# A change to a kernel

A Trainium2 kernel in raw Bass. Each change is traced through the code before it is run; then its result is given, and at the end why.

## The inputs

From the reference program:

~~~python
kernel_name = 'mk_metaformer_d2_conv_nchw128_r2_4f5443'
~~~

The reference program's inputs, by name, type and shape:

~~~text
x: float32 [16, 64, 36, 100]
L0_conv_w_d: float32 [64, 64, 1, 9]
L0_conv_w_u: float32 [64, 64, 1, 9]
L0_conv_w_r: float32 [64, 64, 9, 1]
L0_conv_w_l: float32 [64, 64, 9, 1]
L0_ffn_gate_w: float32 [32, 64]
L0_ffn_gate_b: float32 [32]
L0_ffn_weight1: float32 [32, 65, 256]
L0_ffn_weight2: float32 [32, 257, 64]
L1_conv_w_d: float32 [64, 64, 1, 9]
L1_conv_w_u: float32 [64, 64, 1, 9]
L1_conv_w_r: float32 [64, 64, 9, 1]
L1_conv_w_l: float32 [64, 64, 9, 1]
L1_ffn_W: float32 [64, 64]
L1_ffn_V: float32 [64, 64]
L1_ffn_gamma: float32 [64]
L1_ffn_beta: float32 [64]
~~~

## The kernel

This version passes the check below. Parts that the changes do not touch are left out, as marked.

~~~python
import concourse.bass as bass
from concourse import mybir
from contextlib import ExitStack
B, C, H, W = 16, 64, 36, 100
HB = B // 2
S = H * W
HP, WP = H // 2, W // 2
SLOT = S // 2
HALF = (HB + 1) * SLOT
KT = 9
OFFS = (0, -2, -1, 1, 2)
NO = len(OFFS)
CH_ROWS = 4
CH = CH_ROWS * W
NCH = H // CH_ROWS
RING = 3
E, D1, HID, D2, TOPK = 32, C + 1, 256, 257, 8
NG = 4
TC = 120
NTC = S // TC
SEG = 30
BODY = 4
EPS_C, EPS_T, EPS_BN = 1e-6, 1e-5, 1e-5
def metaformer(nc, x, conv_w, gate_w, gate_b, weight1, weight2, rnn_w, rnn_v, gamma, beta, out, t_dram, x1_dram, x2_dram):
    fp32 = mybir.dt.float32
    ALU = mybir.AluOpType
    ACT = mybir.ActivationFunctionType
    ds = bass.ds
    with ExitStack() as ctx:
        def sb(name, shape):
            return ctx.enter_context(nc.sbuf_tensor(name, shape, fp32))
        def sem(name):
            return ctx.enter_context(nc.semaphore(name))
        img = sb("img", [128, 2 * HALF])
        xl = sb("xl", [128, 2 * S])
        ring = sb("ring", [128, RING * CH])
        sq = sb("sq", [128, 2 * CH])
        rstd = sb("rstd", [128, 2 * CH])
        taps = sb("taps", [128, 4 * NO * 128])
        tt = sb("tt", [TC, 2 * 384])
        pooled = sb("pooled", [D1, B * E])
        ident = sb("ident", [128, 128])
        centre = sb("centre", [128, 128])
        average = sb("average", [128, 128])
        gate = sb("gate", [128, 2 * 128])
        gbias = sb("gbias", [128, 1])
        top8 = sb("top8", [128, TOPK])
        stat = sb("stat", [128, 8])
        lhg = sb("lhg", [128, 2 * 128])
        graw = sb("graw", [E, C])
        vt = sb("vt", [64, 64])
        wraw_r = sb("wraw_r", [64, 128])
        wbd = sb("wbd", [128, 128])
        gb = sb("gb", [64, 2])
        bns = sb("bns", [128, NG * 2 * NCH * 6])
        bnm = sb("bnm", [128, 16])
        brow = sb("brow", [1, 64])
        fold = sb("fold", [128, 128])
        warm = sb("warm", [1, 1])
        eps = sb("eps", [128, 5])
        ones = sb("ones", [1, SEG * B])
        PS = [ctx.enter_context(nc.psum_tensor(f"ps{i}", [128, 512], fp32)) for i in range(8)]
        def half(buf, h):
            return buf[h * 64:(h + 1) * 64]
        wraw = xl[:, 0:2 * C * KT]
        wt = xl[0:64, 2 * C * KT:2 * C * KT + 2 * KT * 128].rearrange("p (a k s o) -> p a k s o", a=2, k=KT, s=2)
        lh = xl[:, S:S + 2 * NG * 128]
        hidden = xl[:, S + 1024:S + 2048]
        outt = xl[0:64, S + 2048:S + 2560]
        yb = xl[0:64, 0:BODY * SEG * B].rearrange("p (s b t) -> p s b t", s=BODY, b=B)
        x2b = xl[0:64, 1920:3840].rearrange("p (b t) -> p b t", b=B)
        ob = xl[0:64, 3840:5760].rearrange("p (b t) -> p b t", b=B)
        wsc = [xl[:, 5760 + h * 64:5824 + h * 64] for h in range(2)]
        wrow = xl[0:64, 5888:5952]
        slots = img[:, :].rearrange("p (z b t) -> p z b t", z=2, b=HB + 1)
        def w1_at(e):
            z, b = [(0, 1), (0, 3), (0, 5), (0, 7), (0, 8)][e // 7]
            return slots[0:D1, z, b, (e % 7) * HID:(e % 7 + 1) * HID]
        def w2_at(c, e):
            return slots[:, 1, 1 + 2 * (2 * c + e // 16), (e % 16) * C:(e % 16 + 1) * C]
        def b2_at(e, n=1):
            if e < 16:
                return slots[0:1, 1, 8, e * C:(e + n) * C]
            return xl[0:1, S + 2560 + (e - 16) * C:S + 2560 + (e - 16 + n) * C]
        setup_dma, consts, gate_t, gate_ready = sem("setup_dma"), sem("consts"), sem("gate_t"), sem("gate_ready")
        centre_ready = sem("centre_ready")
        wdma, wtr, wcp, taps_ready = ([sem(f"{n}{l}") for l in range(2)] for n in ("wdma", "wtr", "wcp", "taps_ready"))
        class Norm:
            def __init__(self, n):
                self.loaded = [sem(f"{n}_loaded{r}") for r in range(RING)]
                self.stored = [sem(f"{n}_stored{r}") for r in range(RING)]
                self.copied = sem(f"{n}_copied")
                self.summed = sem(f"{n}_summed")
                self.centred = sem(f"{n}_centred")
                self.squared = sem(f"{n}_squared")
                self.var = sem(f"{n}_var")
                self.std = sem(f"{n}_std")
                self.rstd = sem(f"{n}_rstd")
                self.normed = sem(f"{n}_normed")
                self.mixed = sem(f"{n}_mixed")
                self.taken = sem(f"{n}_taken")
        ln = [Norm(f"ln{i}") for i in range(4)]
# ... lines 103 to 107 left out
        prob_saved = sem("prob_saved")
        transposed, pool_mm, pool_read = sem("transposed"), sem("pool_mm"), sem("pool_read")
        tt_ready = [sem(f"tt_ready{j}") for j in range(2)]
        ew_dma, hid_mm, hid_act, eo_mm, outt_ready, lh_zero, lh_tr, lh_ready, lhg_ready = (
            sem(n) for n in ("ew_dma", "hid_mm", "hid_act", "eo_mm", "outt_ready", "lh_zero", "lh_tr", "lh_ready", "lhg_ready"))
        rdma, rnn_t, rnn_w_ready, bn_pe, bn_dve, bn_step, rnn_ready = (
            sem(n) for n in ("rdma", "rnn_t", "rnn_w_ready", "bn_pe", "bn_dve", "bn_step", "rnn_ready"))
# ... lines 115 to 117 left out
        step_mm, step_y, seg_done, x2_in, added, out_st = (
            sem(n) for n in ("step_mm", "step_y", "seg_done", "x2_in", "added", "out_st"))
        STEPS = [H - 1, H - 2, W - 1, W - 2]
        LINES0 = [1, H, 2 * H - 1, 2 * H + W - 2]
        STEPS0 = [0, H - 1, 2 * H - 3, 2 * H + W - 4]
        LINES = 2 * H + 2 * W - 4
        assert LINES == LINES0[3] + STEPS[3]
        def nat(t):
            v = t if len(t.shape) == 3 else t.rearrange("b c h w -> b c (h w)")
            return [v[h * HB:(h + 1) * HB].rearrange("b c t -> c b t") for h in range(2)]
        def nat_all(t):
            return t.rearrange("b c t -> c b t")
        def rows_view(p, h):
            return img[p[0]:p[1], h * HALF:(h + 1) * HALF].rearrange("p (b r j) -> p b r j", r=H, j=WP)
        def cols_view(p, h):
            return img[p[0]:p[1], h * HALF:(h + 1) * HALF].rearrange("p (b r j) -> p b r j", r=W, j=HP)
        LOW, HIGH, ALL = (0, 64), (64, 128), (0, 128)
        SIDE = (LOW, HIGH)
# ... lines 136 to 141 left out
        SRC = [nat(x), nat(x), nat(t_dram), nat(x1_dram)]
        DST = [None, nat(t_dram), nat(x1_dram), nat(x2_dram)]
        EPS = [EPS_C, EPS_T, EPS_C, EPS_T]
        N2 = 2 * NCH
        PER = N2 // RING
        def unit(i, g, v):
            return 2 * g + v if i != 2 else g * -2 + (HB - 1 - v)
        def token_pieces(k):
            a, b = k * CH, (k + 1) * CH
            if b <= SLOT:
                return [(0, 0, a, CH)]
            if a >= SLOT:
                return [(0, 1, a - SLOT, CH)]
            return [(0, 0, a, SLOT - a), (SLOT - a, 1, 0, b - SLOT)]
        def slot_tokens(z, b, a, m):
            return slots[:, z, ds(b, 1), a:a + m].rearrange("p b t -> p (b t)")
        def whole(b):
            return slots[:, :, ds(b, 1), :].rearrange("p z b t -> p z (b t)")
        spare = slots[:, :, HB, :]
        def own(eng):
            eng.sem_inc(passed, 1)
        NIT = S // (BODY * SEG)
        HIT = NIT // 2
# ... lines 165 to 196 left out
        def sp_taps(sp, l):
            for q in range(4):
                sp.dma_start(half(wraw, q % 2)[:, (q // 2) * C * KT:(q // 2 + 1) * C * KT],
                             conv_w[4 * l + q].rearrange("o i a b -> o (i a b)")).then_inc(wdma[l], 16)
        @block.sync
        def _(sp):
            sp.dma_start(graw[:, :], gate_w).then_inc(setup_dma, 16)
            for q in range(4):
                sp.dma_start(gbias[q * E:(q + 1) * E, :], gate_b.rearrange("(e a) -> e a", a=1)).then_inc(setup_dma, 16)
            sp_taps(sp, 0)
            sp.dma_start(wraw_r[:, 0:64], rnn_w).then_inc(rdma, 16)
            sp.dma_start(wraw_r[:, 64:128], rnn_v).then_inc(rdma, 16)
            sp.dma_start(gb[:, 0:1], gamma.rearrange("(e a) -> e a", a=1)).then_inc(rdma, 16)
            sp.dma_start(gb[:, 1:2], beta.rearrange("(e a) -> e a", a=1)).then_inc(rdma, 16)
            sp_norm(sp, 0)
            sp_norm(sp, 1)
            sp.wait_ge(pool_read, NG)
            sp.wait_ge(prob_saved, NG)
            for e0 in range(0, E, 7):
                n = min(7, E - e0)
                z, b = [(0, 1), (0, 3), (0, 5), (0, 7), (0, 8)][e0 // 7]
                sp.dma_start(slots[0:D1, z, b, 0:n * HID].rearrange("p (e h) -> p e h", e=n),
                             weight1[e0:e0 + n].rearrange("e d h -> d e h")).then_inc(ew_dma, 16)
            for c in range(2):
                for e0 in (0, 16):
                    sp.dma_start(slots[:, 1, 1 + 2 * (2 * c + e0 // 16), 0:16 * C].rearrange("p (e o) -> p e o", e=16),
                                 weight2[e0:e0 + 16, c * 128:(c + 1) * 128, :].rearrange("e p o -> p e o")).then_inc(ew_dma, 16)
            for e0 in (0, 16):
                sp.dma_start(b2_at(e0, 16).rearrange("p (e o) -> p e o", e=16),
                             weight2[e0:e0 + 16, HID:D2, :].rearrange("e p o -> p e o")).then_inc(ew_dma, 16)
            sp_taps(sp, 1)
            sp_norm(sp, 2)
            sp_norm(sp, 3)
            sp.wait_ge(rnn_ready, 1)
            with sp.Fori(0, NIT) as i:
                sp.dma_start(x2b, nat_all(x2_dram)[:, :, ds(i * (BODY * SEG), BODY * SEG)]).then_inc(x2_in, 16)
                sp.wait_ge(added, i * BODY + 2 * BODY)
                sp.dma_start(nat_all(out.rearrange("b c h w -> b c (h w)"))[:, :, ds(i * (BODY * SEG), BODY * SEG)],
                             ob).then_inc(out_st, 16)
            sp.wait_ge(out_st, 16 * (NIT + 1))
        @block.gpsimd
        def _(pool):
            done = [0]
            def alone(ins):
                done[0] += 1
                ins.then_inc(pool_done, 1)
                pool.wait_ge(pool_done, done[0])
            for buf, value in ((ident, 0.0), (average, 0.0), (fold, 0.0), (gate, 0.0), (wbd, 0.0), (taps, 0.0), (ones, 1.0),
                               (pooled, 1.0)):
                alone(pool.memset(buf[:, :], value))
            for n, value in enumerate(EPS + [EPS_BN]):
                alone(pool.memset(eps[:, n:n + 1], value))
            for h in range(2):
                alone(pool.memset(half(average, h)[:, h * 64:(h + 1) * 64], 1.0 / C))
            for base in (0, 64, -64):
                alone(pool.affine_select(out=fold[:, :], in_=fold[:, :], compare_op=ALU.not_equal, fill=0.5, base=base,
                                         pattern=[[-1, 128]], channel_multiplier=1))
            pool.affine_select(out=ident[:, :], in_=ident[:, :], compare_op=ALU.not_equal, fill=1.0, base=0,
                               pattern=[[-1, 128]], channel_multiplier=1).then_inc(consts, 1)
            with pool.Fori(0, NG) as g:
                pool.wait_ge(prob_ready, g + 1)
                own(pool)
                pool.tensor_copy(whole(2 * g), spare).then_inc(prob_saved, 1)
            pool.wait_ge(pool_read, NG)
            pool.wait_ge(prob_saved, NG)
            pool.memset(lh, 0.0).then_inc(lh_zero, 1)
            pool.wait_ge(lh_ready, 1)
            pool.tensor_copy(lhg[:, :], lh[:, (NG - 1) * 256:NG * 256]).then_inc(lhg_ready, 1)
            with pool.Fori(0, NG - 1) as g:
                pool.wait_ge(ln[2].summed, g * N2 + N2)
                own(pool)
                pool.tensor_copy(lhg[:, :], lh[:, ds(g * -256 + (NG - 2) * 256, 256)]).then_inc(lhg_ready, 1)
        def pe_taps(pe, l):
            pe.wait_ge(wdma[l], 64)
            wk = wraw.rearrange("p (a i k) -> p a k i", a=2, k=KT)
            for a in range(2):
                for k in range(KT):
                    if a == 1 and k % 4 == 0:
                        pe.wait_ge(wcp[l], k // 4 + 1)
                    last = pe.transpose(PS[4 + k // 4][0:64, (k % 4) * 128:(k % 4 + 1) * 128], wk[:, a, k, :], ident[:, :])
                    if k % 4 == 3 or k == KT - 1:
                        last.then_inc(wtr[l], 1)
        def pe_norm(pe, i, before=None, after=None, ending=None):
            st = ln[i]
            with pe.Fori(0, NG) as g:
                for n in range(N2 + 2):
                    if n < N2:
                        r = n % RING
                        if before:
                            before(g, n)
                        if i == 0:
                            pe.wait_ge(st.loaded[r], 32 * (g * PER + (n // RING + 1)))
                        else:
                            pe.wait_ge(st.summed, g * N2 + (n + 1))
                        if n >= RING:
                            pe.wait_ge(st.normed, g * N2 + (n - RING + 1))
                        pe.matmul(PS[r][:, 0:CH], centre[:, :], ring[:, r * CH:(r + 1) * CH], start=True, stop=True
                                  ).then_inc(st.centred, 1)
                    if 1 <= n <= N2:
                        m = n - 1
                        pe.wait_ge(st.squared, g * N2 + (m + 1))
                        if m >= 2:
                            pe.wait_ge(st.std, g * N2 + (m - 1))
                        pe.matmul(PS[3 + m % 2][:, 0:CH], average[:, :], sq[:, (m % 2) * CH:(m % 2 + 1) * CH],
                                  start=True, stop=True).then_inc(st.var, 1)
                    if n >= 2 and after:
                        after(g, n - 2)
                pe.wait_ge(st.normed, g * N2 + N2)
                if ending:
                    ending(g)
                own(pe)
# ... lines 308 to 332 left out
        def pooling(pe, g):
            pe.wait_ge(prob_ready, g + 1)
            for c in range(NTC + 1):
# ... lines 336 to 344 left out
                if c >= 1:
# ... lines 346 to 351 left out
                    last.then_inc(pool_mm, 1)
            pe.wait_ge(pool_read, g + 1)
        def mixture(pe, g, n):
            v, k = n // NCH, n % NCH
# ... lines 356 to 363 left out
        def rnn_input(pe, g, n):
            v, k = n // NCH, n % NCH
            if n >= 2:
                pe.wait_ge(ln[3].taken, g * N2 + (n - 1))
            pe.wait_ge(ln[3].normed, g * N2 + (n + 1))
            for o, z, a, m in token_pieces(k):
                last = pe.matmul(PS[5 + n % 2][:, o:o + m], wbd[:, :], slot_tokens(z, 2 * g + v, a, m), start=True, stop=True)
            last.then_inc(ln[3].mixed, 1)
        def fill_bias(pe, bank, c0, w, first):
            pe.matmul(PS[bank][0:64, c0:c0 + w], brow[:, :], ones[:, c0:c0 + w], start=first, stop=False,
                      skip_group_check=True)
        def fill_input(pe, bank, h, z, t0, c0, w, last):
            acc = PS[bank][0:64, 0:SEG * B].rearrange("p (t b) -> p b t", b=B)
            tok = slots[:, ds(z, 1), 0:HB, ds(t0 + c0, w)].rearrange("p z b t -> p (z b) t")
            pe.matmul(acc[:, h * HB:(h + 1) * HB, c0:c0 + w], wsc[h], tok, start=False, stop=last, skip_group_check=True)
        @block.tensor
        def _(pe):
            pe.wait_ge(consts, 1)
# ... lines 382 to 388 left out
            pe_taps(pe, 0)
            pe.wait_ge(wcp[0], 6)
            pe.wait_ge(centre_ready, 1)
            pe_norm(pe, 0)
            pe.wait_ge(taps_ready[0], 1)
            for k in range(4):
                pe_sweep(pe, 0, k)
# ... lines 396 to 420 left out
            pe_norm(pe, 2, before=lambda g, n: mixture(pe, g, n))
            pe.wait_ge(taps_ready[1], 1)
            for k in range(4):
                pe_sweep(pe, 1, k)
            pe.wait_ge(rnn_w_ready, 1)
            pe_norm(pe, 3, after=lambda g, n: rnn_input(pe, g, n))
            pe.wait_ge(bn_dve, 1)
            pe.matmul(PS[7][:, 0:1], fold[:, :], bnm[:, 0:1], start=True, stop=True).then_inc(bn_pe, 1)
            pe.wait_ge(bn_dve, 2)
            pe.matmul(PS[7][:, 2:3], fold[:, :], bnm[:, 3:4], start=True, stop=True).then_inc(bn_pe, 1)
            pe.wait_ge(bn_dve, 3)
            pe.transpose(PS[7][0:64, 64:128], wrow, ident[0:64, 0:64])
            pe.transpose(PS[7][0:1, 128:192], bnm[0:64, 8:9], ident[0:64, 0:64]).then_inc(bn_pe, 1)
            pe.wait_ge(rnn_ready, 1)
            with pe.Fori(0, 2) as z:
                with pe.Fori(0, HIT) as j:
                    t0 = j * (BODY * SEG)
                    fill_bias(pe, 0, 0, SEG * B, True)
                    for h in range(2):
                        fill_input(pe, 0, h, z, t0, 0, SEG, h == 1)
                    for s in range(BODY):
                        for t in range(SEG):
                            n = s * SEG + t
                            if n == 0:
                                pe.wait_ge(step_y, BODY * SEG)
                                pe.sem_clear(step_y)
                            else:
                                pe.wait_ge(step_y, n)
                            if t == 0:
                                pe.sem_inc(seg_done, 1)
                            prev = yb[:, s, :, t - 1] if t else yb[:, (s - 1) % BODY, :, SEG - 1]
                            pe.matmul(PS[s % 2][0:64, t * B:(t + 1) * B], vt[:, :], prev, start=False, stop=True,
                                      skip_group_check=True).then_inc(step_mm, 1)
                            if s < BODY - 1 and t < 15:
                                if t < 5:
                                    fill_bias(pe, (s + 1) % 2, t * 96, 96, t == 0)
                                else:
                                    h, c = (t - 5) // 5, (t - 5) % 5
                                    fill_input(pe, (s + 1) % 2, h, z, t0 + (s + 1) * SEG, c * 6, 6, t == 14)
            pe.wait_ge(step_y, BODY * SEG)
            pe.sem_inc(seg_done, 1)
        def act_relayout(act, l):
            relayout(act, l, 1, lambda o, a: act.activation(o, a, ACT.Copy))
        def relayout(eng, l, h, move):
            eng.wait_ge(state[l][h], LINES0[2] - 1)
            eng.sem_inc(relaid[l][h], 1)
            with eng.Fori(0, HB) as b:
# ... lines 468 to 474 left out
                last.then_inc(relaid[l][h], 1)
            eng.wait_ge(relaid[l][h], HB + 1)
            eng.sem_inc(state[l][h], 1)
        def act_norm(act, i, copy=False, later=None, ending=None):
            st = ln[i]
            with act.Fori(0, NG) as g:
                def natural(v, piece):
                    h, hp = piece // 2, piece % 2
                    dst = half(xl, h)[:, v * S:(v + 1) * S].rearrange("p (r w) -> p r w", w=W)[:, hp::2, :]
                    src = cols_view(SIDE[hp], h)[:, ds(unit(i, g, v), 1), :, :].rearrange("p b w j -> p j (b w)")
                    ins = act.activation(dst, src, ACT.Copy)
                    if piece == 3:
                        ins.then_inc(st.copied, 1)
                if copy:
                    for piece in range(4):
                        natural(0, piece)
                for n in range(N2 + 1):
                    if n < N2:
                        act.wait_ge(st.centred, g * N2 + (n + 1))
                        if n >= 2:
                            act.wait_ge(st.var, g * N2 + (n - 1))
                        act.activation(sq[:, (n % 2) * CH:(n % 2 + 1) * CH], PS[n % RING][:, 0:CH], ACT.Square
                                       ).then_inc(st.squared, 1)
                    if n >= 1:
                        m = n - 1
                        act.wait_ge(st.var, g * N2 + (m + 1))
                        if m >= 2:
                            act.wait_ge(st.normed, g * N2 + (m - 1))
                        act.activation(rstd[:, (m % 2) * CH:(m % 2 + 1) * CH], PS[3 + m % 2][:, 0:CH], ACT.Sqrt,
                                       bias=eps[:, i:i + 1]).then_inc(st.std, 1)
                    if copy and n in (1, 3, 5, 7):
                        natural(1, n // 2)
                    if later and n < N2:
                        later(g, n)
                if ending:
                    ending(g)
        def take_logits(act, g, k):
            act.wait_ge(ln[1].mixed, g * NCH + (k + 1))
            for o, z, a, m in token_pieces(k):
                last = act.activation(spare[:, z, a:a + m], PS[5 + k % 2][:, o:o + m], ACT.Identity, bias=gbias[:, 0:1])
            last.then_inc(ln[1].taken, 1)
        def route(act, g):
            for k in range(NCH - 2, NCH):
                take_logits(act, g, k)
            act.wait_ge(top_found, g + 1)
            own(act)
            act.activation(whole(2 * g), spare, ACT.Exp, bias=stat[:, 0:1], accum_out=stat[:, 1:2]).then_inc(exp_done, 1)
            act.wait_ge(replaced, g + 1)
            act.activation(spare, spare, ACT.Exp, bias=stat[:, 0:1]).then_inc(exp0_done, 1)
            for c in range(1, NTC, 2):
                take_transposed(act, g, c, lambda o, a: act.activation(o, a, ACT.Copy))
            act.wait_ge(pool_mm, g * NTC + NTC)
            for v in range(2):
                for h in range(2):
                    last = act.activation(pooled[0:C, ds(g * 128 + (2 * v + h) * E, E)],
                                          half(PS[v], h)[:, h * E:(h + 1) * E], ACT.Copy)
            last.then_inc(pool_read, 1)
            act.wait_ge(prob_saved, g + 1)
            own(act)
        def take_transposed(eng, g, c, move):
            eng.wait_ge(transposed, g * NTC + (c + 1))
            if c >= 2:
                eng.wait_ge(pool_mm, g * NTC + (c - 1))
            move(tt[:, (c % 2) * 384:(c % 2 + 1) * 384], PS[5 + c % 2][0:TC, 0:384]).then_inc(tt_ready[c % 2], 1)
        @block.scalar
        def _(act):
            act.wait_ge(setup_dma, 80)
            act.wait_ge(consts, 1)
            act_norm(act, 0)
            act_relayout(act, 0)
            for h in range(2):
                act.wait_ge(state[0][h], LINES)
            act_norm(act, 1, copy=True,
                     later=lambda g, n: take_logits(act, g, n - NCH - 2) if n >= NCH + 2 else None,
                     ending=lambda g: route(act, g))
            for j in range(2):
                act.wait_ge(hid_mm, j + 1)
                act.activation(hidden[:, j * 512:(j + 1) * 512], PS[j][:, :], ACT.Gelu).then_inc(hid_act, 1)
            act_norm(act, 2)
            act_relayout(act, 1)
            for h in range(2):
                act.wait_ge(state[1][h], LINES)
            act_norm(act, 3, copy=True)
            act.wait_ge(bn_pe, 2)
            act.activation(bnm[0:64, 4:5], PS[7][0:64, 2:3], ACT.Sqrt, bias=eps[0:64, 4:5]).then_inc(bn_std, 1)
            act.wait_ge(rnn_ready, 1)
            act.activation(warm[:, :], ones[0:1, 0:1], ACT.Sigmoid)
            with act.Fori(0, NIT) as i:
                for s in range(BODY):
                    act.wait_ge(added, i * BODY + (s + 1))
                    for t in range(SEG):
                        n = s * SEG + t
                        act.wait_ge(step_mm, n + 1)
                        if n == BODY * SEG - 1:
                            act.sem_clear(step_mm)
                        act.activation(yb[:, s, :, t], PS[s % 2][0:64, t * B:(t + 1) * B], ACT.Sigmoid).then_inc(step_y, 1)
        def dve_taps(dve, l):
            for a in range(2):
                for j, (k0, k1) in enumerate(((0, 4), (4, 8), (8, 9))):
                    dve.wait_ge(wtr[l], a * 3 + j + 1)
                    dve.tensor_copy(wt[:, a, k0:k1, :, :],
                                    PS[4 + j][0:64, 0:(k1 - k0) * 128].rearrange("p (k s o) -> p k s o", s=2, o=64)
                                    ).then_inc(wcp[l], 1)
            dve.wait_ge(wcp[l], 6)
            for q in range(4):
                for ip in range(2):
                    for op in range(2):
                        d0, d1 = (-2, 2) if ip == op else (-1, 2) if ip < op else (-2, 1)
                        k0 = 2 * d0 + 4 + ip - op
                        dst = half(taps, ip)[:, q * NO * 128:(q + 1) * NO * 128].rearrange("p (d o c) -> p d o c", d=NO, o=2)
                        last = dve.tensor_copy(dst[:, d0 + 2:d1 + 3, op, :], wt[:, q // 2, k0:k0 + 2 * (d1 - d0) + 1:2, q % 2, :])
            last.then_inc(taps_ready[l], 1)
        def dve_norm(dve, i, later=None, ending=None):
            st = ln[i]
            with dve.Fori(0, NG) as g:
                units = [dve.snap(unit(i, g, v) + 1) for v in range(2)]
                for n in range(N2 + 2):
                    if n < N2 and i > 0:
                        v, k, r = n // NCH, n % NCH, n % RING
                        rc = ring[:, r * CH:(r + 1) * CH]
                        dve.wait_ge(st.loaded[r], 32 * (g * PER + (n // RING + 1)))
                        if i == 2:
                            dve.wait_ge(st.mixed, g * N2 + (n + 1))
                            add = PS[5 + n % 2][:, 0:CH]
                        else:
                            dve.wait_ge(st.copied, g * 2 + (v + 1))
                            add = xl[:, v * S + k * CH:v * S + (k + 1) * CH]
                        dve.tensor_tensor(rc, add, rc, ALU.add).then_inc(st.summed, 1)
                    if 1 <= n <= N2:
                        m = n - 1
                        v, k, r = m // NCH, m % NCH, m % RING
                        dve.wait_ge(st.std, g * N2 + (m + 1))
                        rs = rstd[:, (m % 2) * CH:(m % 2 + 1) * CH]
                        dve.reciprocal(rs, rs).then_inc(st.rstd, 1)
                        dve.wait_ge(st.rstd, g * N2 + (m + 1))
                        if i in (0, 2):
                            for h in range(2):
                                for wp in range(2):
                                    dst = rows_view(SIDE[wp], h)[:, ds(units[v], 1), k * CH_ROWS:(k + 1) * CH_ROWS, :]
                                    pick = (lambda t: half(t, h).rearrange("p (r j e) -> p r j e", j=WP, e=2)[:, :, :, wp])
                                    last = dve.tensor_tensor(dst.rearrange("p b r j -> p (b r) j"), pick(PS[r][:, 0:CH]), pick(rs),
                                                             ALU.mult)
                        elif i == 1:
                            last = dve.tensor_tensor(xl[:, v * S + k * CH:v * S + (k + 1) * CH], PS[r][:, 0:CH], rs, ALU.mult)
                        else:
                            for o, z, a, c in token_pieces(k):
                                last = dve.tensor_tensor(slot_tokens(z, 2 * g + v, a, c), PS[r][:, o:o + c], rs[:, o:o + c], ALU.mult)
                        last.then_inc(st.normed, 1)
                    if n >= 2 and later:
                        later(g, n - 2)
                if ending:
                    ending(g)
        def dve_route(dve, g):
            dve.wait_ge(ln[1].taken, g * NCH + NCH)
            own(dve)
            dve.max(top8[:, :], spare).then_inc(top_max, 1)
            dve.wait_ge(top_max, g + 1)
            dve.tensor_scalar(stat[:, 0:1], top8[:, 0:1], -1.0, None, ALU.mult).then_inc(top_found, 1)
            dve.wait_ge(exp_done, g + 1)
            own(dve)
# ... lines 635 to 638 left out
            dve.wait_ge(prob_diff, g + 1)
            dve.tensor_scalar(spare, spare, stat[:, 2:3], None, ALU.mult).then_inc(prob_ready, 1)
            for c in range(0, NTC, 2):
                take_transposed(dve, g, c, lambda o, a: dve.tensor_copy(o, a))
# ... lines 643 to 652 left out
        def dve_layer(dve, l):
            dve.wait_ge(ln[2 * l].normed, NG * N2)
            for h in range(2):
                dve.sem_inc(state[l][h], 1)
            dve_sweep(dve, l, 0)
            dve_sweep(dve, l, 1)
            relayout(dve, l, 0, lambda o, a: dve.tensor_copy(o, a))
            dve_sweep(dve, l, 2)
            dve_sweep(dve, l, 3)
        def bn_take(dve, g, n):
            dve.wait_ge(ln[3].mixed, g * N2 + (n + 1))
            dve.bn_stats(bns[:, ds(g * (N2 * 6) + n * 6, 6)], PS[5 + n % 2][:, 0:CH]).then_inc(ln[3].taken, 1)
        @block.vector
        def _(dve):
            dve.wait_ge(consts, 1)
            dve.tensor_tensor(centre[:, :], ident[:, :], average[:, :], ALU.subtract).then_inc(centre_ready, 1)
            dve.wait_ge(gate_t, 1)
            for v in range(2):
# ... lines 671 to 674 left out
            dve.wait_ge(rnn_t, 1)
            for h in range(2):
                dve.tensor_copy(half(wbd, h)[:, h * 64:(h + 1) * 64], PS[7][0:64, 64:128])
            dve.tensor_copy(vt[:, :], PS[7][0:64, 128:192]).then_inc(rnn_w_ready, 1)
            dve_taps(dve, 0)
            dve_norm(dve, 0)
            dve_layer(dve, 0)
            dve_norm(dve, 1, ending=lambda g: dve_route(dve, g))
            dve.wait_ge(eo_mm, 1)
            dve.tensor_copy(outt, PS[2][0:64, :]).then_inc(outt_ready, 1)
            dve.wait_ge(lh_zero, 1)
# ... lines 686 to 695 left out
            dve_norm(dve, 3, later=lambda g, n: bn_take(dve, g, n))
            def link(ins, n):
                ins.then_inc(bn_step, 1)
                dve.wait_ge(bn_step, n)
            dve.wait_ge(ln[3].taken, NG * N2)
            dve.bn_aggr(bnm[:, 0:2], bns[:, :]).then_inc(bn_dve, 1)
            dve.wait_ge(bn_pe, 1)
            link(dve.tensor_tensor(bnm[:, 2:3], bnm[:, 0:1], PS[7][:, 0:1], ALU.subtract), 1)
            dve.scalar_tensor_tensor(out=bnm[:, 3:4], in0=bnm[:, 2:3], scalar=bnm[:, 2:3], in1=bnm[:, 1:2],
                                     op0=ALU.mult, op1=ALU.add).then_inc(bn_dve, 1)
            dve.wait_ge(bn_std, 1)
            link(dve.reciprocal(bnm[0:64, 5:6], bnm[0:64, 4:5]), 2)
            link(dve.tensor_tensor(bnm[0:64, 6:7], bnm[0:64, 5:6], gb[:, 0:1], ALU.mult), 3)
            link(dve.tensor_tensor(bnm[0:64, 7:8], PS[7][0:64, 0:1], bnm[0:64, 6:7], ALU.mult), 4)
            link(dve.tensor_tensor(bnm[0:64, 8:9], gb[:, 1:2], bnm[0:64, 7:8], ALU.subtract), 5)
            dve.tensor_scalar(wrow, wraw_r[:, 0:64], bnm[0:64, 6:7], None, ALU.mult).then_inc(bn_dve, 1)
            for h in range(2):
                link(dve.memset(wsc[h], 0.0), 6 + h)
            dve.memset(yb[:, BODY - 1, :, SEG - 1], 0.0).then_inc(step_y, BODY * SEG)
            dve.wait_ge(bn_pe, 3)
            for h in range(2):
                dve.tensor_copy(half(wsc[h], h), PS[7][0:64, 64:128])
            dve.tensor_copy(brow[:, :], PS[7][0:1, 128:192]).then_inc(rnn_ready, 1)
            dve.sem_inc(added, BODY)
            dve.sem_inc(out_st, 16)
            with dve.Fori(0, NIT) as i:
                dve.wait_ge(x2_in, i * 16 + 16)
                dve.wait_ge(out_st, i * 16 + 16)
                for s in range(BODY):
                    dve.wait_ge(seg_done, i * BODY + (s + 2))
                    dve.tensor_tensor(ob[:, :, s * SEG:(s + 1) * SEG], x2b[:, :, s * SEG:(s + 1) * SEG], yb[:, s, :, :],
                                      ALU.add).then_inc(added, 1)
_INS = ['x', 'L0_conv_w_d', 'L0_conv_w_u', 'L0_conv_w_r', 'L0_conv_w_l', 'L0_ffn_gate_w', 'L0_ffn_gate_b', 'L0_ffn_weight1',
        'L0_ffn_weight2', 'L1_conv_w_d', 'L1_conv_w_u', 'L1_conv_w_r', 'L1_conv_w_l', 'L1_ffn_W', 'L1_ffn_V', 'L1_ffn_gamma',
        'L1_ffn_beta']
_OUTS = [((B, C, H, W), 'float32')]
def kernel(**inputs):
# ... lines 733 to 738 left out
    for name in _INS:
        v = _np.ascontiguousarray(inputs[name])
        arrays[f"in_{name}_dram"] = v
        a[name] = nc.dram_tensor(f"in_{name}_dram", v.shape, _mybir.dt.from_np(v.dtype), kind="ExternalInput").ap()
    outs = [nc.dram_tensor(f"out_{i}_dram", shape, _mybir.dt.from_np(_np.dtype(dtype)), kind="ExternalOutput").ap()
            for i, (shape, dtype) in enumerate(_OUTS)]
    scratch = [nc.dram_tensor(f"{n}_dram", (B, C, S), _mybir.dt.float32, kind="Internal").ap() for n in ("t", "x1", "x2")]
# ... lines 746 to 751 left out
~~~

## The check

Each version is built for the chip and then run in the instruction-level simulator with its race detector on. The run must end, and the outputs must be finite and agree with the reference within bounds. A version can fail by a data race, a semaphore race, a deadlock, NaN or inf, wrong values, a read of memory that it has not written, or a refusal by the build. The simulator fills memory that was never written with NaN and refuses most reads of bytes that still belong to an earlier tile.

## Change 1, to the kernel above

~~~diff
--- before.py
+++ after.py
@@ -35,30 +35,31 @@
         xl = sb("xl", [128, 2 * S])
         ring = sb("ring", [128, RING * CH])
         sq = sb("sq", [128, 2 * CH])
-        rstd = sb("rstd", [128, 2 * CH])
+        rstd = sb("rstd", [128, CH])
+        pick = sb("pick", [128, 254])
+        spread = sb("spread", [128, 5 * 128])
         taps = sb("taps", [128, 4 * NO * 128])
         tt = sb("tt", [TC, 2 * 384])
         pooled = sb("pooled", [D1, B * E])
         ident = sb("ident", [128, 128])
         centre = sb("centre", [128, 128])
-        average = sb("average", [128, 128])
+        average = sq[:, 0:128]
         gate = sb("gate", [128, 2 * 128])
         gbias = sb("gbias", [128, 1])
         top8 = sb("top8", [128, TOPK])
         stat = sb("stat", [128, 8])
         lhg = sb("lhg", [128, 2 * 128])
         graw = sb("graw", [E, C])
-        vt = sb("vt", [64, 64])
+        vt = sb("vt", [65, 64])
         wraw_r = sb("wraw_r", [64, 128])
         wbd = sb("wbd", [128, 128])
         gb = sb("gb", [64, 2])
         bns = sb("bns", [128, NG * 2 * NCH * 6])
         bnm = sb("bnm", [128, 16])
-        brow = sb("brow", [1, 64])
         fold = sb("fold", [128, 128])
         warm = sb("warm", [1, 1])
         eps = sb("eps", [128, 5])
-        ones = sb("ones", [1, SEG * B])
+        ones = sb("ones", [1, B])
         PS = [ctx.enter_context(nc.psum_tensor(f"ps{i}", [128, 512], fp32)) for i in range(8)]
         def half(buf, h):
             return buf[h * 64:(h + 1) * 64]
@@ -67,7 +68,7 @@
         lh = xl[:, S:S + 2 * NG * 128]
         hidden = xl[:, S + 1024:S + 2048]
         outt = xl[0:64, S + 2048:S + 2560]
-        yb = xl[0:64, 0:BODY * SEG * B].rearrange("p (s b t) -> p s b t", s=BODY, b=B)
+        yb = xl[0:65, 0:BODY * SEG * B].rearrange("p (s b t) -> p s b t", s=BODY, b=B)
         x2b = xl[0:64, 1920:3840].rearrange("p (b t) -> p b t", b=B)
         ob = xl[0:64, 3840:5760].rearrange("p (b t) -> p b t", b=B)
         wsc = [xl[:, 5760 + h * 64:5824 + h * 64] for h in range(2)]
@@ -83,7 +84,7 @@
                 return slots[0:1, 1, 8, e * C:(e + n) * C]
             return xl[0:1, S + 2560 + (e - 16) * C:S + 2560 + (e - 16 + n) * C]
         setup_dma, consts, gate_t, gate_ready = sem("setup_dma"), sem("consts"), sem("gate_t"), sem("gate_ready")
-        centre_ready = sem("centre_ready")
+        centre_ready, pick_ready, spread_ready = sem("centre_ready"), sem("pick_ready"), sem("spread_ready")
         wdma, wtr, wcp, taps_ready = ([sem(f"{n}{l}") for l in range(2)] for n in ("wdma", "wtr", "wcp", "taps_ready"))
         class Norm:
             def __init__(self, n):
@@ -94,8 +95,10 @@
                 self.centred = sem(f"{n}_centred")
                 self.squared = sem(f"{n}_squared")
                 self.var = sem(f"{n}_var")
+                self.kept = sem(f"{n}_kept")
                 self.std = sem(f"{n}_std")
                 self.rstd = sem(f"{n}_rstd")
+                self.spread = sem(f"{n}_spread")
                 self.normed = sem(f"{n}_normed")
                 self.mixed = sem(f"{n}_mixed")
                 self.taken = sem(f"{n}_taken")
@@ -146,6 +149,8 @@
         PER = N2 // RING
         def unit(i, g, v):
             return 2 * g + v if i != 2 else g * -2 + (HB - 1 - v)
+        def stat_rows(n):
+            return n % 4, 2 * (n // 4)
         def token_pieces(k):
             a, b = k * CH, (k + 1) * CH
             if b <= SLOT:
@@ -253,6 +258,18 @@
                                          pattern=[[-1, 128]], channel_multiplier=1))
             pool.affine_select(out=ident[:, :], in_=ident[:, :], compare_op=ALU.not_equal, fill=1.0, base=0,
                                pattern=[[-1, 128]], channel_multiplier=1).then_inc(consts, 1)
+            alone(pool.memset(pick[:, :], 0.0))
+            for h in range(2):
+                alone(pool.memset(half(pick, h)[:, 126 + h:127 + h], 1.0 / C))
+            alone(pool.memset(spread[:, :], 0.0))
+            pool.sem_inc(pick_ready, 1)
+            for n in range(N2 + 2):
+                for h in range(2):
+                    q, p = stat_rows(n)
+                    part = spread[:, p * 64 + h * 64:p * 64 + (h + 1) * 64]
+                    alone(pool.affine_select(out=part, in_=part, compare_op=ALU.not_equal, fill=1.0, base=-(32 * q + p + h),
+                                             pattern=[[0, 64]], channel_multiplier=1))
+            pool.sem_inc(spread_ready, 1)
             with pool.Fori(0, NG) as g:
                 pool.wait_ge(prob_ready, g + 1)
                 own(pool)
@@ -289,16 +306,24 @@
                         else:
                             pe.wait_ge(st.summed, g * N2 + (n + 1))
                         if n >= RING:
-                            pe.wait_ge(st.normed, g * N2 + (n - RING + 1))
+                            pe.wait_ge(st.kept, g * N2 + (n - RING + 1))
                         pe.matmul(PS[r][:, 0:CH], centre[:, :], ring[:, r * CH:(r + 1) * CH], start=True, stop=True
                                   ).then_inc(st.centred, 1)
-                    if 1 <= n <= N2:
-                        m = n - 1
+                    if n >= 2:
+                        m = n - 2
+                        q, p = stat_rows(m)
+                        c0 = 126 - 32 * q - p
                         pe.wait_ge(st.squared, g * N2 + (m + 1))
-                        if m >= 2:
-                            pe.wait_ge(st.std, g * N2 + (m - 1))
-                        pe.matmul(PS[3 + m % 2][:, 0:CH], average[:, :], sq[:, (m % 2) * CH:(m % 2 + 1) * CH],
-                                  start=True, stop=True).then_inc(st.var, 1)
+                        pe.matmul(PS[3][:, 0:CH], pick[:, c0:c0 + 128], sq[:, (m % 2) * CH:(m % 2 + 1) * CH],
+                                  start=(m == 0), stop=(m == N2 - 1)).then_inc(st.var, 1)
+                pe.wait_ge(st.rstd, g + 1)
+                for n in range(N2 + 2):
+                    if n < N2:
+                        q, p = stat_rows(n)
+                        if n >= RING:
+                            pe.wait_ge(st.normed, g * N2 + (n - RING + 1))
+                        pe.matmul(PS[n % RING][:, 0:CH], spread[32 * q:32 * q + 32, p * 64:p * 64 + 128],
+                                  rstd[32 * q:32 * q + 32, :], start=True, stop=True).then_inc(st.spread, 1)
                     if n >= 2 and after:
                         after(g, n - 2)
                 pe.wait_ge(st.normed, g * N2 + N2)
@@ -369,13 +394,10 @@
             for o, z, a, m in token_pieces(k):
                 last = pe.matmul(PS[5 + n % 2][:, o:o + m], wbd[:, :], slot_tokens(z, 2 * g + v, a, m), start=True, stop=True)
             last.then_inc(ln[3].mixed, 1)
-        def fill_bias(pe, bank, c0, w, first):
-            pe.matmul(PS[bank][0:64, c0:c0 + w], brow[:, :], ones[:, c0:c0 + w], start=first, stop=False,
-                      skip_group_check=True)
-        def fill_input(pe, bank, h, z, t0, c0, w, last):
+        def fill_input(pe, bank, h, z, t0, c0, w, first):
             acc = PS[bank][0:64, 0:SEG * B].rearrange("p (t b) -> p b t", b=B)
             tok = slots[:, ds(z, 1), 0:HB, ds(t0 + c0, w)].rearrange("p z b t -> p (z b) t")
-            pe.matmul(acc[:, h * HB:(h + 1) * HB, c0:c0 + w], wsc[h], tok, start=False, stop=last, skip_group_check=True)
+            pe.matmul(acc[:, h * HB:(h + 1) * HB, c0:c0 + w], wsc[h], tok, start=first, stop=True, skip_group_check=True)
         @block.tensor
         def _(pe):
             pe.wait_ge(consts, 1)
@@ -389,6 +411,8 @@
             pe_taps(pe, 0)
             pe.wait_ge(wcp[0], 6)
             pe.wait_ge(centre_ready, 1)
+            pe.wait_ge(pick_ready, 1)
+            pe.wait_ge(spread_ready, 1)
             pe_norm(pe, 0)
             pe.wait_ge(taps_ready[0], 1)
             for k in range(4):
@@ -435,9 +459,8 @@
             with pe.Fori(0, 2) as z:
                 with pe.Fori(0, HIT) as j:
                     t0 = j * (BODY * SEG)
-                    fill_bias(pe, 0, 0, SEG * B, True)
                     for h in range(2):
-                        fill_input(pe, 0, h, z, t0, 0, SEG, h == 1)
+                        fill_input(pe, 0, h, z, t0, 0, SEG, h == 0)
                     for s in range(BODY):
                         for t in range(SEG):
                             n = s * SEG + t
@@ -449,14 +472,12 @@
                             if t == 0:
                                 pe.sem_inc(seg_done, 1)
                             prev = yb[:, s, :, t - 1] if t else yb[:, (s - 1) % BODY, :, SEG - 1]
-                            pe.matmul(PS[s % 2][0:64, t * B:(t + 1) * B], vt[:, :], prev, start=False, stop=True,
-                                      skip_group_check=True).then_inc(step_mm, 1)
-                            if s < BODY - 1 and t < 15:
-                                if t < 5:
-                                    fill_bias(pe, (s + 1) % 2, t * 96, 96, t == 0)
-                                else:
-                                    h, c = (t - 5) // 5, (t - 5) % 5
-                                    fill_input(pe, (s + 1) % 2, h, z, t0 + (s + 1) * SEG, c * 6, 6, t == 14)
+                            for c in range(2):
+                                last = pe.matmul(PS[s % 2][c * 32:(c + 1) * 32, t * B:(t + 1) * B], vt[:, c * 32:(c + 1) * 32],
+                                                 prev, start=False, stop=True, skip_group_check=True)
+                            last.then_inc(step_mm, 1)
+                            if s < BODY - 1 and t < 20:
+                                fill_input(pe, (s + 1) % 2, t // 10, z, t0 + (s + 1) * SEG, (t % 10) * 3, 3, t == 0)
             pe.wait_ge(step_y, BODY * SEG)
             pe.sem_inc(seg_done, 1)
         def act_relayout(act, l):
@@ -475,7 +496,7 @@
                 last.then_inc(relaid[l][h], 1)
             eng.wait_ge(relaid[l][h], HB + 1)
             eng.sem_inc(state[l][h], 1)
-        def act_norm(act, i, copy=False, later=None, ending=None):
+        def act_norm(act, i, copy=False, ending=None):
             st = ln[i]
             with act.Fori(0, NG) as g:
                 def natural(v, piece):
@@ -488,33 +509,28 @@
                 if copy:
                     for piece in range(4):
                         natural(0, piece)
-                for n in range(N2 + 1):
-                    if n < N2:
-                        act.wait_ge(st.centred, g * N2 + (n + 1))
-                        if n >= 2:
-                            act.wait_ge(st.var, g * N2 + (n - 1))
-                        act.activation(sq[:, (n % 2) * CH:(n % 2 + 1) * CH], PS[n % RING][:, 0:CH], ACT.Square
-                                       ).then_inc(st.squared, 1)
-                    if n >= 1:
-                        m = n - 1
-                        act.wait_ge(st.var, g * N2 + (m + 1))
-                        if m >= 2:
-                            act.wait_ge(st.normed, g * N2 + (m - 1))
-                        act.activation(rstd[:, (m % 2) * CH:(m % 2 + 1) * CH], PS[3 + m % 2][:, 0:CH], ACT.Sqrt,
-                                       bias=eps[:, i:i + 1]).then_inc(st.std, 1)
+                for n in range(N2):
+                    act.wait_ge(st.kept, g * N2 + (n + 1))
+                    if n >= 2:
+                        act.wait_ge(st.var, g * N2 + (n - 1))
+                    act.activation(sq[:, (n % 2) * CH:(n % 2 + 1) * CH], xl[:, n * CH:(n + 1) * CH], ACT.Square
+                                   ).then_inc(st.squared, 1)
                     if copy and n in (1, 3, 5, 7):
                         natural(1, n // 2)
-                    if later and n < N2:
-                        later(g, n)
+                act.wait_ge(st.var, g * N2 + N2)
+                act.activation(rstd[:, :], PS[3][:, 0:CH], ACT.Sqrt, bias=eps[:, i:i + 1]).then_inc(st.std, 1)
                 if ending:
                     ending(g)
+                elif copy:
+                    act.wait_ge(st.normed, g * N2 + N2)
+                    own(act)
         def take_logits(act, g, k):
             act.wait_ge(ln[1].mixed, g * NCH + (k + 1))
             for o, z, a, m in token_pieces(k):
                 last = act.activation(spare[:, z, a:a + m], PS[5 + k % 2][:, o:o + m], ACT.Identity, bias=gbias[:, 0:1])
             last.then_inc(ln[1].taken, 1)
         def route(act, g):
-            for k in range(NCH - 2, NCH):
+            for k in range(NCH):
                 take_logits(act, g, k)
             act.wait_ge(top_found, g + 1)
             own(act)
@@ -544,9 +560,7 @@
             act_relayout(act, 0)
             for h in range(2):
                 act.wait_ge(state[0][h], LINES)
-            act_norm(act, 1, copy=True,
-                     later=lambda g, n: take_logits(act, g, n - NCH - 2) if n >= NCH + 2 else None,
-                     ending=lambda g: route(act, g))
+            act_norm(act, 1, copy=True, ending=lambda g: route(act, g))
             for j in range(2):
                 act.wait_ge(hid_mm, j + 1)
                 act.activation(hidden[:, j * 512:(j + 1) * 512], PS[j][:, :], ACT.Gelu).then_inc(hid_act, 1)
@@ -567,7 +581,7 @@
                         act.wait_ge(step_mm, n + 1)
                         if n == BODY * SEG - 1:
                             act.sem_clear(step_mm)
-                        act.activation(yb[:, s, :, t], PS[s % 2][0:64, t * B:(t + 1) * B], ACT.Sigmoid).then_inc(step_y, 1)
+                        act.activation(yb[0:64, s, :, t], PS[s % 2][0:64, t * B:(t + 1) * B], ACT.Sigmoid).then_inc(step_y, 1)
         def dve_taps(dve, l):
             for a in range(2):
                 for j, (k0, k1) in enumerate(((0, 4), (4, 8), (8, 9))):
@@ -588,7 +602,7 @@
             st = ln[i]
             with dve.Fori(0, NG) as g:
                 units = [dve.snap(unit(i, g, v) + 1) for v in range(2)]
-                for n in range(N2 + 2):
+                for n in range(N2 + 1):
                     if n < N2 and i > 0:
                         v, k, r = n // NCH, n % NCH, n % RING
                         rc = ring[:, r * CH:(r + 1) * CH]
@@ -600,25 +614,28 @@
                             dve.wait_ge(st.copied, g * 2 + (v + 1))
                             add = xl[:, v * S + k * CH:v * S + (k + 1) * CH]
                         dve.tensor_tensor(rc, add, rc, ALU.add).then_inc(st.summed, 1)
-                    if 1 <= n <= N2:
+                    if n >= 1:
                         m = n - 1
-                        v, k, r = m // NCH, m % NCH, m % RING
-                        dve.wait_ge(st.std, g * N2 + (m + 1))
-                        rs = rstd[:, (m % 2) * CH:(m % 2 + 1) * CH]
-                        dve.reciprocal(rs, rs).then_inc(st.rstd, 1)
-                        dve.wait_ge(st.rstd, g * N2 + (m + 1))
+                        dve.wait_ge(st.centred, g * N2 + (m + 1))
+                        dve.tensor_copy(xl[:, m * CH:(m + 1) * CH], PS[m % RING][:, 0:CH]).then_inc(st.kept, 1)
+                dve.wait_ge(st.std, g + 1)
+                dve.reciprocal(rstd[:, :], rstd[:, :]).then_inc(st.rstd, 1)
+                for n in range(N2 + 2):
+                    if n < N2:
+                        v, k = n // NCH, n % NCH
+                        xc, rs = xl[:, n * CH:(n + 1) * CH], PS[n % RING][:, 0:CH]
+                        dve.wait_ge(st.spread, g * N2 + (n + 1))
                         if i in (0, 2):
                             for h in range(2):
                                 for wp in range(2):
                                     dst = rows_view(SIDE[wp], h)[:, ds(units[v], 1), k * CH_ROWS:(k + 1) * CH_ROWS, :]
-                                    pick = (lambda t: half(t, h).rearrange("p (r j e) -> p r j e", j=WP, e=2)[:, :, :, wp])
-                                    last = dve.tensor_tensor(dst.rearrange("p b r j -> p (b r) j"), pick(PS[r][:, 0:CH]), pick(rs),
-                                                             ALU.mult)
+                                    parity = (lambda t: half(t, h).rearrange("p (r j e) -> p r j e", j=WP, e=2)[:, :, :, wp])
+                                    last = dve.tensor_tensor(dst.rearrange("p b r j -> p (b r) j"), parity(xc), parity(rs), ALU.mult)
                         elif i == 1:
-                            last = dve.tensor_tensor(xl[:, v * S + k * CH:v * S + (k + 1) * CH], PS[r][:, 0:CH], rs, ALU.mult)
+                            last = dve.tensor_tensor(xc, xc, rs, ALU.mult)
                         else:
                             for o, z, a, c in token_pieces(k):
-                                last = dve.tensor_tensor(slot_tokens(z, 2 * g + v, a, c), PS[r][:, o:o + c], rs[:, o:o + c], ALU.mult)
+                                last = dve.tensor_tensor(slot_tokens(z, 2 * g + v, a, c), xc[:, o:o + c], rs[:, o:o + c], ALU.mult)
                         last.then_inc(st.normed, 1)
                     if n >= 2 and later:
                         later(g, n - 2)
@@ -675,7 +692,7 @@
             dve.wait_ge(rnn_t, 1)
             for h in range(2):
                 dve.tensor_copy(half(wbd, h)[:, h * 64:(h + 1) * 64], PS[7][0:64, 64:128])
-            dve.tensor_copy(vt[:, :], PS[7][0:64, 128:192]).then_inc(rnn_w_ready, 1)
+            dve.tensor_copy(vt[0:64, :], PS[7][0:64, 128:192]).then_inc(rnn_w_ready, 1)
             dve_taps(dve, 0)
             dve_norm(dve, 0)
             dve_layer(dve, 0)
@@ -711,11 +728,12 @@
             dve.tensor_scalar(wrow, wraw_r[:, 0:64], bnm[0:64, 6:7], None, ALU.mult).then_inc(bn_dve, 1)
             for h in range(2):
                 link(dve.memset(wsc[h], 0.0), 6 + h)
-            dve.memset(yb[:, BODY - 1, :, SEG - 1], 0.0).then_inc(step_y, BODY * SEG)
+            link(dve.memset(yb[64:65], 1.0), 8)
+            dve.memset(yb[0:64, BODY - 1, :, SEG - 1], 0.0).then_inc(step_y, BODY * SEG)
             dve.wait_ge(bn_pe, 3)
             for h in range(2):
                 dve.tensor_copy(half(wsc[h], h), PS[7][0:64, 64:128])
-            dve.tensor_copy(brow[:, :], PS[7][0:1, 128:192]).then_inc(rnn_ready, 1)
+            dve.tensor_copy(vt[64:65, :], PS[7][0:1, 128:192]).then_inc(rnn_ready, 1)
             dve.sem_inc(added, BODY)
             dve.sem_inc(out_st, 16)
             with dve.Fori(0, NIT) as i:
@@ -723,7 +741,7 @@
                 dve.wait_ge(out_st, i * 16 + 16)
                 for s in range(BODY):
                     dve.wait_ge(seg_done, i * BODY + (s + 2))
-                    dve.tensor_tensor(ob[:, :, s * SEG:(s + 1) * SEG], x2b[:, :, s * SEG:(s + 1) * SEG], yb[:, s, :, :],
+                    dve.tensor_tensor(ob[:, :, s * SEG:(s + 1) * SEG], x2b[:, :, s * SEG:(s + 1) * SEG], yb[0:64, s, :, :],
                                       ALU.add).then_inc(added, 1)
 _INS = ['x', 'L0_conv_w_d', 'L0_conv_w_u', 'L0_conv_w_r', 'L0_conv_w_l', 'L0_ffn_gate_w', 'L0_ffn_gate_b', 'L0_ffn_weight1',
         'L0_ffn_weight2', 'L1_conv_w_d', 'L1_conv_w_u', 'L1_conv_w_r', 'L1_conv_w_l', 'L1_ffn_W', 'L1_ffn_V', 'L1_ffn_gamma',
~~~

### Trace

1. The diff, hunk by hunk.
   - Buffers: `rstd` halves to 400 columns; `pick` [128,254] and `spread` [128,640] are new; `average` becomes `sq[:, 0:128]`; `vt` gets 65 rows; `brow` goes; `ones` shrinks to [1,16].
   - `yb` takes partitions 0 to 64.
   - Semaphores: `pick_ready`, `spread_ready`, `kept`, `spread` are new.
   - `stat_rows(n)` returns (n % 4, 2*(n//4)).
   - Pool builds `pick` and `spread` after `consts`.
   - `pe_norm`: the centring ring waits on `kept`; variances accumulate in PS[3]; a second loop spreads `rstd` into PS[0..2].
   - `fill_bias` is removed; `fill_input` takes `first`; the scan's matmul is split into two 32-column halves.
   - `act_norm`: squares are read from `xl`; one Sqrt per group; `later` is gone, so `route` takes all nine logits.
   - `dve_norm`: each centred chunk is copied to `xl[:, m*CH:(m+1)*CH]`; one reciprocal; a second loop multiplies.
   - Tail: ones in `yb[64:65]`, bias in `vt[64:65]`, final add on `yb[0:64]`.

2. Space: -1600 + 1016 + 2560 - 512 - 256 - 1856 bytes per partition is negative, so no growth. `average` as a slice of `sq`: Pool fills it before `consts`, DVE reads it for `centre` and increments `centre_ready`, and PE waits `centre_ready` before any centring. ACT's first `sq` write needs `kept`, hence `centred`. The alias is ordered.

3. `pick` and `spread` indices. n=0: q=0, p=0, c0=126, slice 126:254, exactly the width. The 1/C column 126+h lands on output row h. n=7: q=3, p=2, c0=28, rows 98 and 99. n=17: q=1, p=8, c0=86, rows 40 and 41. `spread` for n=17 takes columns 512:640, the last ones, rows 32:64; the fill sets partition 32q+p+h, which is 40+h. Pool covers n up to 19, so p=8 is complete for all q. Every row of PS[3] is written (zeros elsewhere), and Sqrt adds eps, so the reciprocal is finite. Each Pool fill uses `alone`, which waits on its own completion, and PE waits for both ready semaphores. Indices agree.

4. Is the PS[3] accumulation sound? `start=(m == 0)` clears the bank's bits, and the next 17 matmuls add. All write 128 rows and columns 0:400. The next group's start comes after `pe.wait_ge(st.rstd, g + 1)`, and that follows the ACT read through `std`. Yes.

5. Spread matmuls: K=32 at partitions 32q, so neighbours sit in different row tiles. The Trainium skill's page on PSUM warns of two row tiles in one bank at once. Neighbours n, n+1, n+2 use banks 0, 1, 2, and n+3 waits `normed` for n. PS[0..2] were last read by `kept` copies, all before `std` and `rstd`. No clash.

6. First-phase waits in group 0. PE n=3 waits kept ≥ 1; DVE chunk 0 waits centred ≥ 1. ACT square n=2 waits var ≥ 1, which PE issues at n=2 after squared ≥ 1. DVE sum n=9 in norm 1 waits copied ≥ 2, issued by ACT after square 7, which needs kept ≥ 8; DVE gives that at n=8. The last var, m=17, is issued at PE n=19. Nothing printed cycles. `sp_norm` and `logits` are left out, so their waits cannot be judged here.

7. `xl` in norm 1: the sum reads chunk n at DVE step n, and the kept copy overwrites chunk n-1, already read. ACT's natural(1) writes columns 3600 up and finishes before sum 9, while kept chunk 9 comes at n=10. In norm 3, `act.wait_ge(st.normed, g * N2 + N2)` holds the next group's natural copies. In norm 0 the tap buffers in `xl` were consumed: DVE waited `wcp` ≥ 6 after `wtr`, and its own reads of `wt` precede. These hold.

8. Norm 2 is different: `xl` was not touched by it before. The new copy has no condition on i: `dve.tensor_copy(xl[:, m * CH:(m + 1) * CH], PS[m % RING][:, 0:CH])`. Over 18 chunks it covers columns 0 to 7199. What still lives there? `lh = xl[:, S:S + 2 * NG * 128]` is columns 3600:4624. Chunk 9 is 3600:4000, chunk 10 is 4000:4400, chunk 11 is 4400:4800. All of `lh` is overwritten in group 0.

9. Is `lh` read after that? Pool copies `lh[:, 768:1024]` into `lhg` once before the loop, for group 0. Then trip g=0 waits `ln[2].summed` ≥ 18 and copies `lh[:, ds(g * -256 + (NG - 2) * 256, 256)]`, that is `lh[:, 512:768]`, columns 4112:4368 of `xl`. Summed 18 is incremented by DVE at n=17; kept chunk 10 was written at n=11. So Pool picks up centred activations of chunk 10. Trip g=1, at summed ≥ 36, copies 3856:4112, inside chunks 9 and 10. Trip g=2 copies 3600:3856, inside chunk 9. Nothing in the diff moves `lh`, saves it, or rebuilds it.

10. Is this a race first? Before sum 17 DVE had waited for centred 16, whose PE matmul waited kept ≥ 13, which includes chunk 10. Thus the overwrite is complete before summed 18, and Pool's read comes in order after it. On the other side, the first `lhg` copy and the next group's overwrite depend on `mixture`'s wait, which is left out; the `mixed` wait before each sum ties DVE to it. The printed lines show an ordered read of wrong bytes, without a certain race.

11. Effect: `lhg` holds the block of expert outputs that `mixture` multiplies by the saved probabilities. For groups 1, 2 and 3 it holds normalisation data of order one, finite. The sum goes to x1 and through layer 1 to the output, so most images are wrong.

12. Scan hunk. `fill_input` h=0 starts, clearing the bank's bits in quadrants 0 and 1; h=1 overwrites cleared columns. For s+1, t=0..19 gives 2 halves of 10×3=30 tokens, all covered before the bank is used. The bias comes from row 64 of `vt` times ones in `yb`, set under link 8 before `step_y` and `rnn_ready`. K=65 from partition 0 and 32-column output halves are legal. The semaphore increment sits on the last half, and matmuls complete in order. `bn_step` reaches 8 in sequence. Clean.

13. Weighing: one certain fault stands, the loss of `lh` during norm 2's first group, read by Pool in the three later copies. It is ordered and finite, so the run should end with numbers that miss the reference. A race report ranks lower, since it would need a missing edge in unseen lines. The forecast is wrong values.

Verdict before the run: it gives wrong values (chance of passing: 4 in 100).

### Result

The version failed with a data race.

~~~text
RaceCondition: Single-core race (core 0)
WRITE(xl) without proper synchronization with prior op READ(xl) which is DVE instruction #18, but this WRITE is only synchronized with DVE instructions through #14.
Prior Instruction I-5452 : DVE TensorCopy out=[dt.float32@taps_set+163904:[[2560, 64], [128, 5], [1, 64]]] in=[dt.float32@xl_set+1152:[[7200, 64], [256, 5], [1, 64]]] 
Current Instruction I-5483 : DVE TensorCopy wait:S[ln0_centred]>=R[DVE_tmp_5480] out=[dt.float32@xl_set+800:[[7200, 128], [1, 400]]] in=[dt.float32@ps2_set:[[512, 128], [1, 400]]]  update:S[ln0_kept]++1
~~~

## Trying a fix

The prior instruction is a DVE copy in `dve_taps`, reading `wt` from column 1152 of `xl`. The current one is the new copy of chunk 2 in `ln[0]`: it starts at 800, ends at 1199, and overlaps. `centred` comes from PE, which waited only for `wcp[0]` before `pe_norm`, so DVE is known only through #14, short of #18. The change's unconditional copy into `xl` set this off; step 7 trusted program order. DVE must wait for its last `wt` read. A wait on `taps_ready[l]` inside `dve_taps` also covers layer 1. The same copy destroys `lh`, as step 9 found, so Pool must save blocks 0 to 2 first: 768 columns, the width of `tt`, likely idle after pooling.

~~~diff
--- before.py
+++ after.py
@@ -40,5 +40,6 @@
         spread = sb("spread", [128, 5 * 128])
         taps = sb("taps", [128, 4 * NO * 128])
-        tt = sb("tt", [TC, 2 * 384])
+        lh_keep = sb("tt", [128, 2 * 384])
+        tt = lh_keep[0:TC, :]
         pooled = sb("pooled", [D1, B * E])
         ident = sb("ident", [128, 128])
@@ -279,9 +280,10 @@
             pool.memset(lh, 0.0).then_inc(lh_zero, 1)
             pool.wait_ge(lh_ready, 1)
+            alone(pool.tensor_copy(lh_keep[:, :], lh[:, 0:(NG - 1) * 256]))
             pool.tensor_copy(lhg[:, :], lh[:, (NG - 1) * 256:NG * 256]).then_inc(lhg_ready, 1)
             with pool.Fori(0, NG - 1) as g:
                 pool.wait_ge(ln[2].summed, g * N2 + N2)
                 own(pool)
-                pool.tensor_copy(lhg[:, :], lh[:, ds(g * -256 + (NG - 2) * 256, 256)]).then_inc(lhg_ready, 1)
+                pool.tensor_copy(lhg[:, :], lh_keep[:, ds(g * -256 + (NG - 2) * 256, 256)]).then_inc(lhg_ready, 1)
         def pe_taps(pe, l):
             pe.wait_ge(wdma[l], 64)
@@ -599,4 +601,5 @@
                         last = dve.tensor_copy(dst[:, d0 + 2:d1 + 3, op, :], wt[:, q // 2, k0:k0 + 2 * (d1 - d0) + 1:2, q % 2, :])
             last.then_inc(taps_ready[l], 1)
+            dve.wait_ge(taps_ready[l], 1)
         def dve_norm(dve, i, later=None, ending=None):
             st = ln[i]
~~~

The wait covers every DVE read of `wt` before a chunk is kept. Pool saves three `lh` blocks before `lhg_ready` can likely release `mixture`, hence before DVE overwrites them. `tt` keeps its bytes per partition, and Pool already waits for `pool_read`. The risk is in unseen lines: a use of `tt` that a slice does not serve, an unprinted reader of `xl`, or a wait in `sp_norm` or `logits`. A pass is more likely than not. Chance of passing: 76 in 100.

The patched version passed the check.

The pass confirms both parts together; neither was tested alone, and it was not run on a chip. The wait adds the missing completion edge and `lh_keep` preserves the three blocks. "waited only for `wcp[0]`" is false: PE also ran `pe.wait_ge(centre_ready, 1)`. That `tt` is idle and what releases `mixture` were guesses at left-out lines.

## Why change 1 failed

The deciding rule is the message's: in this checker, queue order on VectorE does not order a read with a later write. In the passing kernel norm 0 did not write `xl`, and the `xl` writes after it stood behind PE's wait on `taps_ready`, which followed `pe_norm(pe, 0)`. That link runs through the sweeps, whose lines are left out, so it is inferred from the pass.

On a chip harm is unlikely (not run): the Trainium skill's page on VectorE's perf modes measures same-engine staleness for read-after-write, which vanishes with one intervening op. This pair is a read and then a write, its page on PSUM calls the VectorE queue strict FIFO, and twelve more `taps` copies lie between the pair.

The trace in hindsight. Step 7 went wrong: "its own reads of `wt` precede. These hold." It took DVE issue order for completion in the checker. The printed `dve_taps` shows 16 copies with one increment and no DVE wait after them, and `dve_norm` for i=0 follows at once. Step 13 then said that a race report "would need a missing edge in unseen lines", which is false: the edge is missing in printed lines, in norm 0, long before `lh` matters.

Steps 8 to 11 hold against the printed code. The failing run stopped earlier, so no run shows the loss of `lh` by itself. The patched version lacks it: Pool saves `lh[:, 0:(NG - 1) * 256]` to `lh_keep` before it increments `lhg_ready`, and the three later copies read from there.

To carry over. When a change lets an engine write a buffer that the same engine read earlier, find a wait or an explicit drain before the first overlapping write that covers the completion of those reads, either directly or through another engine that waited for it. This checker does not accept queue order on VectorE, even for a read followed by a write.
